# A change to a kernel

A Trainium2 kernel in raw Bass. Each change is traced through the code before it is run; then its result is given, and at the end why.

## The inputs

From the reference program:

~~~python
kernel_name = 'mk_seq_preln_d1_jaxref_r8_38cda3'
_drawn_inputs = setup_inputs
def setup_inputs(seed: int=0):
    np.random.seed(seed)
    _w = jnp.asarray
    def _L0_attn_setup():
        import jax, jax.numpy as jnp
        import numpy as np
        HEADS, D_MODEL, D_V = (16, 128, 64)
        D_K = D_MODEL // HEADS
        key = jax.random.key(seed)
        k1, k2, k3, k4, k5 = jax.random.split(key, 5)
        B, T = (2, 256)
        s = 1.0 / np.sqrt(D_MODEL)
        return {'x': jax.random.normal(k1, (B, T, D_MODEL), dtype=jnp.float32), 'Wq': jax.random.normal(k2, (D_MODEL, HEADS * D_K), dtype=jnp.float32) * s, 'Wk': jax.random.normal(k3, (D_MODEL, HEADS * D_K), dtype=jnp.float32) * s, 'Wv': jax.random.normal(k4, (D_MODEL, HEADS * D_V), dtype=jnp.float32) * s, 'Wo': jax.random.normal(k5, (HEADS * D_V, D_MODEL), dtype=jnp.float32) * (1.0 / np.sqrt(HEADS * D_V))}
    _L0_attn_in = _L0_attn_setup()
    def _L0_ffn_setup():
        import jax, jax.numpy as jnp
        import numpy as np
        NUM_EXPERTS = 8
        EXPERT_CAPACITY = 2.0
        key = jax.random.key(seed)
        k1, k2, k3, k4 = jax.random.split(key, 4)
        B, T, C, H, E = (4, 512, 128, 512, NUM_EXPERTS)
        x = jax.random.normal(k1, (B, T, C), jnp.float32)
        gate_w = jax.random.normal(k2, (C, E), jnp.float32) * 0.02
        w1 = jax.random.normal(k3, (E, C, H), jnp.float32) * 0.02
        w2 = jax.random.normal(k4, (E, H, C), jnp.float32) * 0.02
        return {'x': x, 'gate_w': gate_w, 'w1': w1, 'w2': w2}
    _L0_ffn_in = _L0_ffn_setup()
    _d = {'L0_attn_x': _L0_attn_in['x'], 'L0_attn_Wq': _L0_attn_in['Wq'], 'L0_attn_Wk': _L0_attn_in['Wk'], 'L0_attn_Wv': _L0_attn_in['Wv'], 'L0_attn_Wo': _L0_attn_in['Wo'], 'L0_ffn_gate_w': _L0_ffn_in['gate_w'], 'L0_ffn_w1': _L0_ffn_in['w1'], 'L0_ffn_w2': _L0_ffn_in['w2']}
    _x0 = _d['L0_attn_x']
    _d['L0_attn_x'] = jax.random.normal(jax.random.fold_in(jax.random.key(seed), 1), (16, 256, 128), dtype=_x0.dtype)
    del _x0
    return _d
def setup_inputs(seed=0):
    import zlib
    import numpy as np
    out = dict(_drawn_inputs(seed))
    spreads = {}
    factors = {'L0_ffn_gate_w': 5.358, 'L0_ffn_w1': 4.79, 'L0_ffn_w2': 4.711}
    for name, (base, spread) in spreads.items():
        noise = np.random.default_rng([zlib.crc32(name.encode()), seed]).standard_normal(out[name].shape)
        drawn = base * np.exp(spread * noise) if base else spread * noise
        out[name] = jnp.asarray(drawn.astype(out[name].dtype))
    for name, factor in factors.items():
        out[name] = (out[name] * factor).astype(out[name].dtype)
    return out
~~~

## The kernel

This version passes the check below. Parts that the changes do not touch are left out, as marked.

~~~python
import numpy as np
import concourse.bass as bass
from concourse import mybir
from contextlib import ExitStack
F32 = mybir.dt.float32
F32R = mybir.dt.float32r
BF16 = mybir.dt.bfloat16
U32 = mybir.dt.uint32
ALU = mybir.AluOpType
ACT = mybir.ActivationFunctionType
AX = mybir.AxisListType
P = 128
B, T, D = 16, 256, 128
TB = T // P
H, DK, DV = 16, 8, 64
HG = 4
G = H // HG
ROWS = P // HG
HALF = P // 2
UNITS = B * G
E, FF = 8, 512
CAP = 2 * T // E
HC = FF // P
EPS = 1e-5
MASKED = -1e30
RING = 2
EP = E // 2
QB = 4
LB = 2
LOADS = B // LB
LAST = B - QB
PASS = B // 2
STATIC = 10
# ... lines 34 to 39 stand in the diff
TOPS_BEHIND = {3: range(0, 6), 4: range(10, 15)}
LAST_PLACES_AT = 12
GATHERED_AT = {1: (5,), 2: (6,), 3: (7,), 8: (12,), 9: (13,), 10: (14,), 11: (15,)}
def has(index, n):
    return not isinstance(index, int) or 0 <= index < n
def await_count(engine, sem, count):
    if not isinstance(count, int) or count > 0:
        engine.wait_ge(sem, count)
# ... lines 48 to 52 left out
def f32(ap):
    return ap.bitcast(F32)
def block_kernel(nc, x, w_q, w_k, w_v, w_o, gate_w, w1, w2, out):
    x_tiles = x.rearrange("b (t p) d -> p (b t) d", p=P)
    out_tiles = out.rearrange("b (t p) d -> p (b t) d", p=P)
    with ExitStack() as ctx:
        def sb(name, shape, dt=F32, scope=ctx):
            return scope.enter_context(nc.sbuf_tensor(name, shape, dt))
        def ps(name, shape):
            return ctx.enter_context(nc.psum_tensor(name, shape, F32))
# ... lines 63 to 69 stand in the diff
        gate_sb = sb("gate_sb", [P, E])
        neg_half = sb("neg_half", [P, TB])
# ... lines 72 to 86 left out
        shifted = sb("shifted", [P, PASS * TB, E])
        total = sb("total", [P, PASS * TB])
        inv_total = sb("inv_total", [P, PASS * TB])
        probs = sb("probs", [P, TB, PASS, E])
# ... lines 91 to 93 left out
        top8 = sb("top8", [HALF, CAP // 8, 8])
        top_at = sb("top_at", [HALF, CAP // 8, 8], U32)
        tok_row = sb("tok_row", [HALF, CAP], BF16)
        tok_twice = sb("tok_twice", [HALF, 2, CAP])
        prob_twice = sb("prob_twice", [HALF, 2, CAP])
        slot_tok = sb("slot_tok", [P, EP, B])
# ... lines 100 to 106 stand in the diff
        with ExitStack() as early:
            def sa(name, shape, dt=F32):
                return sb(name, shape, dt, early)
            k_diag_even = sa("k_diag_even", [P, G, HG, T], F32R)
            k_diag = [k_diag_even, sa("k_diag_odd", [P, G, HG, T], F32R)]
            qT = [sa(f"qT{r}", [P, G, T], F32R) for r in range(RING)]
# ... lines 113 to 130 left out
            wo_sb = sa("wo_sb", [P, H * DV // P, D])
# ... lines 132 to 137 left out
            xn1 = sa("xn1", [P, TB, D])
            early_end = nc.sbuf_base
        w1_hi = sb("w1_hi", [P, E, FF], F32R)
        xin = [[sb(f"xin_hi{r}", [P, E, QB, CAP], F32R), sb(f"xin_lo{r}", [P, E, QB, CAP], F32R)] for r in range(RING)]
# ... lines 142 to 153 stand in the diff
        s0_ps = ps("s0_ps", [P, HG, P])
        s1_ps = ps("s1_ps", [P, HG, T])
        t_ps = [ps(f"t_ps{r}", [P, 512]) for r in range(RING)]
        ctx_ps = ps("ctx_ps", [P, 2, T])
        misc_ps = [ps(f"misc_ps{r}", [P, 512]) for r in range(RING)]
        pick_ps = [misc_ps[0][:, :].rearrange("p (e s) -> p e s", e=E),
                   s0_ps[:, :, :].rearrange("p i (a s) -> p (i a) s", a=2)]
        h_ps = [s1_ps[:, 2 * r:2 * r + 2, :] for r in range(RING)]
        y_ps = t_ps[1][:, :].rearrange("p (q d) -> p q d", q=QB)
        side_ps = t_ps[0]
        out_ps = ctx_ps[:, :, :].rearrange("p t (a d) -> p t a d", a=2)
        last_out_ps = [to.rearrange("p (t a d) -> p t a d", t=TB, a=2)
                       for to in (misc_ps[0][:, :], s0_ps[:, :, :].rearrange("p i q -> p (i q)"),
                                  t_ps[0][:, :], misc_ps[1][:, :])]
        last_place = [half for part in (xin_hi[0], xin_lo[0]) for half in
                      (part[:, 0:EP, :, :].rearrange("p e q s -> p e (q s)"),
                       part[:, EP:E, :, :].rearrange("p e q s -> p e (q s)"))]
# ... lines 171 to 178 stand in the diff
            return place[b % RING][:, :, :] if b < LAST else last_place[b - LAST]
        XPARTS = (0, 1, 4, 8, 12, 16)
# ... lines 181 to 208 left out
        qk_loaded = sem("qk_loaded")
# ... lines 210 to 217 left out
        filled0 = sem("filled0")
# ... lines 219 to 225 left out
        ctx_ready = sem("ctx_ready")
        wo_done = sem("wo_done")
        x1_ready = sem("x1_ready")
# ... lines 229 to 240 left out
        w2_loaded = sem("w2_loaded")
# ... lines 242 to 256 left out
        pick_done = sem("pick_done")
        xin_hi_ready = sem("xin_hi_ready")
# ... lines 259 to 264 stand in the diff
        y_lo_ready = sem("y_lo_ready")
        place_ready = sem("place_ready")
        out_done = sem("out_done")
        out_hi_added = sem("out_hi_added")
        out_ready = sem("out_ready")
        stored = sem("stored")
        QK_STORES = 16 * 8
        QK_LOADS = 16 * (1 + HG)
# ... lines 273 to 286 left out
        def at(u, units):
            return isinstance(u, int) and u in units
        block = ctx.enter_context(nc.Block())
        @block.sync
        def _(sp):
            def load_x(i):
                part = slice(XPARTS[i] * TB, XPARTS[i + 1] * TB)
                sp.dma_start(x_all[:, part, :], x_tiles[:, part, :]).then_inc(x_loaded[i], 16)
            def load_rows(b, groups, loaded, heads=range(HG)):
                sp.dma_start(f32(qT[b % RING][:, groups, :]),
                             q_rows.rearrange("(j i) r d t -> (i r d) j t", j=G)[:, groups, :]).then_inc(loaded, 16)
                for i in heads:
                    sp.dma_start(f32(k_diag[b % RING][i * ROWS:(i + 1) * ROWS, groups, i, :]),
                                 k_rows.rearrange("(j i) r d t -> i (r d) j t", j=G)[i][:, groups, :]).then_inc(loaded, 16)
            w2_parts = w2.rearrange("e (k p) c -> p e k c", p=P)
            load_x(0)
            sp.dma_start(wv_raw[:, :], w_v).then_inc(wv_loaded, 16)
            load_x(1)
            sp.dma_start(wo_sb[:, :, :], w_o.rearrange("(c p) n -> p c n", p=P)).then_inc(wo_loaded, 16)
            sp.dma_start(gate_sb[:, :], gate_w).then_inc(wo_loaded, 16)
            for b in range(B):
                sp.wait_ge(qk_hi_done, b + 1)
                await_count(sp, qk_loaded, QK_LOADS * b)
# ... lines 310 to 312 left out
                sp.wait_ge(qk_lo_done, b + 1)
# ... lines 314 to 316 left out
                sp.wait_ge(qk_stored, QK_STORES * (b + 1))
                if b < RING:
                    sp.wait_ge(zeroed[b], 3 + b)
                await_count(sp, s1_done, G * (b - 1))
# ... lines 321 to 327 left out
                if b == 4:
                    sp.dma_start(w1_raw[:, :, :], w1.rearrange("e c h -> c e h")).then_inc(w1_loaded, 16)
                if b == 6:
                    sp.dma_start(w2_first[:, :, :, :], w2_parts[:, 0:EP, :, :]).then_inc(w2_loaded, 16)
            rows = tok_rows.rearrange("(b e) s -> b (e s)", e=E)
            def store_toks(p):
                part = slice(p * HALF, (p + 1) * HALF)
                sp.wait_ge(row_ready[p], 1)
                sp.dma_start(tok_rows[part, :], tok_row[:, :]).then_inc(row_stored, 16)
                sp.wait_ge(row_stored, 16 * (p + 1))
            def load_toks(i):
                await_count(sp, pick_ready, (i - 1) * LB)
                if i < RING:
                    sp.wait_ge(qk_done, B)
                    sp.wait_ge(xT_done, B)
                    sp.wait_ge(w_lo, 3)
                sp.dma_start(toks[i % RING][:, :, :],
# ... lines 345 to 348 left out
            sp.wait_ge(ctx_done, UNITS - G)
            sp.dma_start(w2_rest[:, :, :, :], w2_parts[:, EP:E, :, :]).then_inc(w2_loaded, 16)
            for i in range(RING, LOADS // 2):
                load_toks(i)
# ... lines 353 to 361 stand in the diff
            nc.gpsimd.memset(ident[:, :], 0.0).then_inc(consts, 1)
# ... lines 363 to 367 left out
            for m in (ident, ident_bf):
# ... lines 369 to 384 left out
            def half_products():
# ... lines 386 to 394 left out
                for at in (HALF - 1, P - 1):
                    nc.gpsimd.affine_select(out=half_masks[:, 1, :], in_=half_masks[:, 1, :], compare_op=ALU.not_equal,
                                            fill=MASKED, base=-at, pattern=[[0, HALF]], channel_multiplier=1).then_inc(halves, 1)
                    nc.gpsimd.affine_select(out=half_rows[:, 1, lower], in_=half_rows[:, 1, lower], compare_op=ALU.not_equal,
                                            fill=1.0, base=-at, pattern=[[0, HALF]], channel_multiplier=1).then_inc(halves, 1)
                    nc.gpsimd.affine_select(out=half_rows[:, 1, upper], in_=half_rows[:, 1, upper], compare_op=ALU.not_equal,
                                            fill=0.0, base=-at, pattern=[[0, HALF]], channel_multiplier=1).then_inc(halves, 1)
                    pool.wait_ge(halves, 7 if at < HALF else 10)
# ... lines 403 to 412 left out
            def split_w1(e):
# ... lines 414 to 419 stand in the diff
                    if j == 1 and has(b + 2, B):
# ... lines 421 to 423 left out
                    if has(u, UNITS):
                        pool.wait_ge(inv0, u + 1)
                        await_count(pool, t_done, (u - 1) * 3)
# ... lines 427 to 430 left out
                    if has(u, UNITS):
                        pool.wait_ge(inv1, u + 1)
                        nc.gpsimd.tensor_tensor(
# ... lines 434 to 439 stand in the diff
            norm1_scale(0)
# ... lines 441 to 443 left out
            for j in range(1, G):
# ... lines 445 to 453 left out
            norm_scale(B - 2)
# ... lines 455 to 465 stand in the diff
            act.dma_start(wqk_raw[:, 1, :], w_k).then_inc(wqk_loaded, 16)
            act.wait_ge(wqk_loaded, 32)
            for w in range(2):
                nc.scalar.activation(wqk_hi[:, w, :], wqk_raw[:, w, :], ACT.Copy,
                                     scale=(DK ** -0.5 if w == 0 else 1.0)).then_inc(w_hi, 1)
            def zero_keys(r, j, done):
                act.wait_ge(consts, 4)
                nc.scalar.activation(k_diag[r][:, j, :, :].rearrange("p i t -> p (i t)"),
                                     eps_sb[:, 0:1].broadcast_to([P, HG * T]), ACT.Copy, scale=0.0).then_inc(done, 1)
            def repeat_weights():
                act.wait_ge(w_hi, 2)
                for w in range(2):
                    nc.scalar.activation(own_w_hi[:, w, :].rearrange("p (i r d) -> p i r d", i=HG, r=4),
                                         bcast(f32(wqk_hi[:, w, 0:HG * DK]).rearrange("p (i d) -> p i d", i=HG), 2, 4),
                                         ACT.Copy).then_inc(own_w, 1)
            def split_norms(b, par, source=misc_ps[0]):
                act.wait_ge(xT_done, b + 1)
                nc.scalar.activation(xT_hi[par][:, :], source[:, 0:T], ACT.Copy).then_inc(xT_hi_done, 1)
            def split_qk(b):
                act.wait_ge(qk_done, b + 1)
                await_count(act, qk_stored, QK_STORES * b)
                nc.scalar.activation(qk_hi[:, :, :], misc_ps[0][:, :].rearrange("p (a t) -> p a t", a=2),
                                     ACT.Copy).then_inc(qk_hi_done, 1)
            def copy_values(w, q, vb, source=misc_ps[0]):
                act.wait_ge(v_done, w + 1)
                await_count(act, ctx_done, w - q - G)
                nc.scalar.activation(v_sb[vb][:, q % 2, (q // 2) * 512:(q // 2 + 1) * 512],
                                     source[:, :], ACT.Copy).then_inc(v_ready, 1)
# ... lines 494 to 499 left out
            def copy_turned(w, rm):
                act.wait_ge(t_done, w * 3 + 1)
                await_count(act, ctx_done, w - 1)
                nc.scalar.activation(probT[rm][:, 0:512], t_ps[rm][:, :], ACT.Copy).then_inc(t_act, 1)
            def copy_turned_late(w, rm):
                act.wait_ge(t_done, w * 3 + 2)
                nc.scalar.activation(probT[rm][:, 512:1024], t_ps[1 - rm][:, :], ACT.Copy).then_inc(t_act, 1)
            def copy_xg(b):
                act.wait_ge(xn2_ready, b + 1)
                nc.scalar.activation(xg_hi[:, bass.ds(b * TB, TB), :], xn2[:, :, :], ACT.Copy).then_inc(xg_hi_done, 1)
            def split_w1(ep):
                pair = slice(2 * ep, 2 * ep + 2)
                if ep == 0:
                    act.wait_ge(w1_loaded, 16)
                    act.wait_ge(s1_done, UNITS - G)
                    act.wait_ge(s0_done, UNITS - G)
                nc.scalar.activation(w1_hi[:, pair, :], w1_raw[:, pair, :], ACT.Copy).then_inc(w1_hi_done, 1)
# ... lines 517 to 519 left out
            def copy_xin(b):
# ... lines 521 to 524 left out
                await_count(act, h_done, (b // QB - 1) * 16)
                nc.scalar.activation(xin_hi[b // QB % RING][:, :, b % QB, :], pick_ps[b % RING],
# ... lines 527 to 534 stand in the diff
                    act.wait_ge(ctx_done, UNITS)
                    act.wait_ge(t_done, 3 * UNITS)
                await_count(act, out_done, (m // QB - 1) * QB)
                nc.scalar.activation(y_parts[m // QB % RING][:, :, m % EP, 0, :], y_sb[m % RING][:, :, :],
                                     ACT.Copy).then_inc(y_hi_ready, 1)
            def batch(b, par):
                for j in range(G):
                    u = b * G + j
                    r1, r2, rm = (j + 1) % RING, j % RING, (j + 1) % RING
                    if has(u + 1, UNITS):
                        act.wait_ge(max0, u + 2)
                        await_count(act, normed, u * 2)
# ... lines 547 to 574 left out
            nc.scalar.activation(wv_hi[:, :], wv_raw[:, :], ACT.Copy).then_inc(w_hi, 1)
# ... lines 576 to 586 left out
            for i in range(2, HG):
                act.dma_start(f32(k_diag[0][i * ROWS:(i + 1) * ROWS, 1:G, i, :]),
                              k_rows.rearrange("(j i) r d t -> i (r d) j t", j=G)[i][:, 1:G, :]).then_inc(qk_loaded, 16)
# ... lines 590 to 593 left out
            copy_values(1, 1, 0, misc_ps[1])
            batches(act, batch)
            copy_turned(63, 1)
# ... lines 597 to 602 stand in the diff
                split_w1(ep)
            for n in range(B + 2):
# ... lines 605 to 607 left out
                if n < B:
                    if n == 0:
                        act.wait_ge(v_done, UNITS)
# ... lines 611 to 617 stand in the diff
                        gelu(n, k)
                        if k == 1:
# ... lines 620 to 625 left out
                        if n == 2 and k == 3:
                            weights(1)
                            nc.scalar.activation(holds_gelu[:, :], eps_sb[:, 0:1], ACT.Gelu)
# ... lines 629 to 633 left out
        def _(dve):
# ... lines 635 to 649 left out
            def split_qk_weights():
                dve.wait_ge(w_hi, 2)
                nc.vector.scalar_tensor_tensor(out=wqk_lo[:, 0, :], in0=wqk_raw[:, 0, :], scalar=DK ** -0.5,
                                               in1=f32(wqk_hi[:, 0, :]), op0=ALU.mult, op1=ALU.subtract).then_inc(w_lo, 1)
                nc.vector.tensor_tensor(wqk_lo[:, 1, :], wqk_raw[:, 1, :], f32(wqk_hi[:, 1, :]),
                                        ALU.subtract).then_inc(w_lo, 1)
# ... lines 656 to 688 left out
            def norm1(b):
                dve.wait_ge(rstd1_done, b + 1)
                await_count(dve, xT_done, b)
                norm(xn1, lambda tb: x_all[:, b * TB + tb, :], mv1, rstd1, xn1_ready)
            def split_norms(b, par, source=misc_ps[0]):
                dve.wait_ge(xT_hi_done, b + 1)
                nc.vector.tensor_tensor(xT_lo[par][:, :], source[:, 0:T], f32(xT_hi[par][:, :]),
                                        ALU.subtract).then_inc(xT_ready, 1)
            def split_qk(b):
                dve.wait_ge(qk_hi_done, b + 1)
                nc.vector.tensor_tensor(qk_lo[:, :, :], misc_ps[0][:, :].rearrange("p (a t) -> p a t", a=2),
                                        f32(qk_hi[:, :, :]), ALU.subtract).then_inc(qk_lo_done, 1)
            def add_x(b):
                tiles = bass.ds(b * TB, TB)
                dve.wait_ge(wo_done, (b + 1) * G)
                nc.vector.tensor_tensor(x_all[:, tiles, :], misc_ps[1][:, 0:T].rearrange("p (t d) -> p t d", t=TB),
                                        x_all[:, tiles, :], ALU.add).then_inc(x1_ready, 1)
# ... lines 706 to 759 left out
            def top_round(p, s):
                k, part = s // 3, s % 3
# ... lines 762 to 771 left out
            def tops(p):
                dve.wait_ge(found[p], CAP // 8)
# ... lines 774 to 781 left out
            def slots(p):
                dve.wait_ge(twiceT_done[p], 1)
                for to, at_ in ((slot_tok, T), (slot_prob, T + HALF)):
                    by_pair = side_ps[:, at_:at_ + HALF].rearrange("p (b ep h) -> p h ep b", b=PASS, h=2)
                    for half in range(2):
                        rows = slice(half * CAP, (half + 1) * CAP)
                        nc.vector.tensor_copy(to[rows, :, p * PASS:(p + 1) * PASS],
                                              by_pair[rows, half, :, :]).then_inc(slots_ready[p], 1)
            def picks(b):
# ... lines 791 to 795 left out
                await_count(dve, pick_done, b - 1)
# ... lines 797 to 800 left out
            def split_xin(b):
# ... lines 802 to 804 left out
                await_count(dve, h_done, (b // QB - 1) * 16)
                nc.vector.tensor_tensor(xin_lo[b // QB % RING][:, :, b % QB, :], pick_ps[b % RING],
                                        f32(xin_hi[b // QB % RING][:, :, b % QB, :]), ALU.subtract).then_inc(xin_lo_ready, 1)
# ... lines 808 to 811 left out
            def placing(b):
# ... lines 813 to 819 left out
                for ep in range(EP):
                    last = nc.vector.tensor_scalar(place_of(b)[:, ep, :], col_no[:, :],
                                                   slot_tok[:, ep, b:b + 1], None, ALU.is_equal)
                last.then_inc(place_ready, 1)
            def add_out(b):
                tiles = slice(b * TB, (b + 1) * TB)
                dve.wait_ge(out_done, b + 1)
                nc.vector.tensor_tensor(x_all[:, tiles, :], out_ps_of(b)[:, :, 0, :], x_all[:, tiles, :],
                                        ALU.add).then_inc(out_hi_added, 1)
# ... lines 829 to 834 stand in the diff
                if m == 0:
                    dve.wait_ge(normed, 2 * UNITS)
# ... lines 837 to 842 stand in the diff
                    r1, r2, rm = (j + 1) % RING, j % RING, (j + 1) % RING
# ... lines 844 to 852 left out
                    if has(u + 2, UNITS) and has(u + 1, UNITS):
                        nc.vector.tensor_copy(s0_ps[:, :, :], bcast(causal[:, :], 1, HG)).then_inc(filled0, 1)
# ... lines 855 to 926 left out
            nc.vector.tensor_tensor(wv_lo[:, :], wv_raw[:, :], f32(wv_hi[:, :]), ALU.subtract).then_inc(w_lo, 1)
# ... lines 928 to 932 left out
            nc.vector.tensor_copy(s0_ps[:, :, :], bcast(causal[:, :], 1, HG)).then_inc(filled0, 1)
# ... lines 934 to 957 left out
            for n in range(B + 2):
# ... lines 959 to 977 left out
                if LAST_PLACES_AT <= n < LAST_PLACES_AT + QB:
                    dve.wait_ge(h_done, 4 * LAST)
# ... lines 980 to 992 stand in the diff
                    take_gathered(b)
# ... lines 994 to 998 left out
                if has(b, LAST):
                    add_out(b)
                b = {4: -1, 5: 1}.get(n, n - 3)
                if has(b, LAST):
                    await_count(dve, out_done, b - 1)
                    placing(b)
            for b in range(LAST, B):
                add_out(b)
        @block.tensor
        def _(pe):
# ... lines 1009 to 1034 left out
            def first_scores(q, kb):
                nc.tensor.matmul(s0_ps[:, :, :], qT[kb][:, q, 0:P], k_diag[kb][:, q, :, 0:P], start=False, stop=True,
                                 skip_group_check=True).then_inc(s0_done, 1)
# ... lines 1038 to 1049 left out
            def turn(w, rm):
# ... lines 1051 to 1053 left out
                for f in range(2):
                    await_count(pe, *((t_act, w * 2) if f == 0 else (t_dve, w)))
# ... lines 1056 to 1067 left out
            def contexts(w, g, vb, r):
# ... lines 1069 to 1071 left out
                await_count(pe, ctx_ready, w)
# ... lines 1073 to 1106 left out
            def turn_tops(p):
                pe.wait_ge(twice_ready[p], 2)
                nc.tensor.transpose(side_ps[:, T:T + HALF], tok_twice[:, :, :].rearrange("p h s -> p (h s)"), ident[0:HALF, 0:HALF])
                nc.tensor.transpose(side_ps[:, T + HALF:T + P], prob_twice[:, :, :].rearrange("p h s -> p (h s)"),
                                    ident[0:HALF, 0:HALF]).then_inc(twiceT_done[p], 1)
            def gather(b):
# ... lines 1113 to 1115 left out
                await_count(pe, xin_lo_ready, b - 1)
# ... lines 1117 to 1121 left out
            def hidden(n, k):
                quarter = n // QB
                if k == 0:
                    if n < EP:
                        pe.wait_ge(w1_ready, 2 * n + 2)
                    pe.wait_ge(xin_hi_ready, (quarter + 1) * QB)
                    pe.wait_ge(xin_lo_ready, (quarter + 1) * QB)
                    if n == 0:
                        pe.wait_ge(exp1, UNITS)
                e = 2 * (n % EP) + k // 2
                await_count(pe, h_ready, 4 * n + k - 1)
                for c in range(2):
# ... lines 1134 to 1136 left out
                    to = h_ps[k % 2][:, c, :]
                    nc.tensor.matmul(to, w1_hi[:, e, at_], xh, start=True, stop=False)
# ... lines 1139 to 1158 stand in the diff
                    for ep in pairs:
                        last = nc.tensor.matmul(out_ps_of(b)[:, tb, :, :], place_of(b)[:, ep, tb * P:(tb + 1) * P],
                                                y_parts[b // QB % RING][:, b % QB, ep, :, :],
# ... lines 1162 to 1167 stand in the diff
                    r1, r2, rm = (j + 1) % RING, j % RING, (j + 1) % RING
                    if has(u + 1, UNITS):
                        await_count(pe, exp1, u + 1)
                        second_scores((j + 1) % G, par if j < 3 else 1 - par)
                    if has(u - 2, UNITS):
                        w, g = u - 2, (j - 2) % G
                        vb = par if j >= 2 else 1 - par
                        contexts(w, g, vb, r2)
                    if j == 2 and has(b + 2, B):
                        await_count(pe, v_ready, u + 2)
                        turn_first_norms(b + 2)
                    if j == 3 and has(b + 2, B):
                        pe.wait_ge(xT_ready, b + 3)
                        await_count(pe, v_ready, u + 2)
# ... lines 1182 to 1190 left out
                    if j == 1 and has(b - 2, B):
                        pe.wait_ge(xn2_ready, b - 1)
                        pe.wait_ge(v_ready, u + 2 if has(u + 1, UNITS) else UNITS)
                        await_count(pe, gate_ready, b - 2 if has(b - 3, B) else 0)
                        turn_norms(b - 2, misc_ps[0])
                    if has(u - 3, UNITS):
                        w, g = u - 3, (j - 3) % G
                        pe.wait_ge(ctx_ready, w + 1)
                        if g == 0:
                            await_count(pe, x1_ready, b)
# ... lines 1201 to 1205 left out
                    if at(u, (62,)):
                        gather(0)
# ... lines 1208 to 1213 stand in the diff
                        if at(u, (0,)):
                            pe.wait_ge(qk_lo_done, 2)
                        if at(u, (44,)):
                            pe.wait_ge(rounds[0], 1)
                        if j == 0:
                            await_count(pe, gate_ready, b - 2 if has(b - 3, B) else 0)
                        if j == 1:
                            await_count(pe, x2T_ready, b - 1 if has(b - 2, B) else 0)
                        if j == 2 and has(b + 2, B):
                            pe.wait_ge(xT_ready, b + 3)
# ... lines 1224 to 1234 stand in the diff
            pe.wait_ge(xT_ready, 1)
            queries_keys(0)
# ... lines 1237 to 1239 left out
            first_scores(0, 0)
            pe.wait_ge(halves, 10)
            second_scores(0, 0)
            turn_first_norms(1, misc_ps[1])
# ... lines 1244 to 1251 left out
            pe.wait_ge(qk_loaded, QK_LOADS)
            pe.wait_ge(filled0, 1)
# ... lines 1254 to 1258 left out
            pe.wait_ge(ctx_ready, 62)
# ... lines 1260 to 1265 left out
            pe.wait_ge(ctx_ready, 63)
# ... lines 1267 to 1272 left out
            pe.wait_ge(ctx_ready, 64)
            project(63, 3, 1)
            hidden(0, 3)
            pe.wait_ge(gate_ready, B - 2)
            pe.wait_ge(slots_ready[0], 4)
# ... lines 1278 to 1284 stand in the diff
                    hidden(n, 0)
                    hidden(n, 1)
# ... lines 1287 to 1289 left out
                for b in GATHERED_AMID.get(n, ()):
                    gather(b)
# ... lines 1292 to 1302 stand in the diff
                    turn_tops(1)
                if n == 3:
                    pe.wait_ge(gate_ready, B)
                    turn_probs(1, side_ps[0:HALF, 0:T])
                if n == 1:
# ... lines 1308 to 1340 stand in the diff
        arrays[f"in_{name}"] = a
        aps.append(nc.dram_tensor(f"in_{name}", a.shape, mybir.dt.from_np(a.dtype), kind="ExternalInput").ap())
    result = nc.dram_tensor("out_0", [B, T, D], F32, kind="ExternalOutput").ap()
# ... lines 1344 to 1346 left out
~~~

## The check

Each version is built for the chip and then run in the instruction-level simulator with its race detector on. The run must end, and the outputs must be finite and agree with the reference within bounds. A version can fail by a data race, a semaphore race, a deadlock, NaN or inf, wrong values, a read of memory that it has not written, or a refusal by the build. The simulator fills memory that was never written with NaN and refuses most reads of bytes that still belong to an earlier tile.

## Change 1, to the kernel above

~~~diff
--- before.py
+++ after.py
@@ -34,6 +34,7 @@
 GATHERED_AMID = {7: (8, 9)}
 GATHERED_AFTER = {7: (10, 11)}
 SPLIT_UNITS = (60, 61, 62)
+W2_UNITS = tuple(range(47, 55))
 W1_UNITS = (59, 60, 61, 62)
 TOP_UNITS = {**{u: (u - 45,) for u in range(45, 56)}, **{u: tuple(range(11 + 3 * (u - 56), 14 + 3 * (u - 56))) for u in range(56, 60)}}
 TOPS_AHEAD = {4: range(6, 10), 5: range(15, 23)}
@@ -63,7 +64,11 @@
         def sem(name):
             return ctx.enter_context(nc.semaphore(name))
         x_all = sb("x_all", [P, B * TB, D])
+        with nc.sbuf_tensor("h_raw", [P, RING, 2, QB * CAP], F32) as h_raw:
+            pass
         xg_hi = sb("xg_hi", [P, B * TB, D], F32R)
+        with nc.sbuf_tensor("y_turned", [P, RING, QB, 2 * CAP], F32) as y_turned:
+            pass
         xg_lo = sb("xg_lo", [P, B * TB, D], F32R)
         gate_logit = sb("gate_logit", [P, B * TB, E])
         ident = sb("ident", [P, P])
@@ -100,7 +105,10 @@
         slot_prob = sb("slot_prob", [P, EP, B])
         tok_no = sb("tok_no", [P, TB])
         col_no = sb("col_no", [P, T], BF16)
-        w2_first = sb("w2_first", [P, EP, HC, D])
+        with nc.sbuf_tensor("w2_first", [P, EP, HC, D], F32) as w2_first:
+            pass
+        w2_first_lo = sb("w2_first_lo", [P, EP, HC, D], F32R)
+        w2_first_hi = sb("w2_first_hi", [P, EP, HC, D], F32R)
         with nc.sbuf_tensor("w1_raw", [P, E, FF], F32) as w1_raw:
             pass
         w1_lo = sb("w1_lo", [P, E, FF], F32R)
@@ -142,12 +150,16 @@
         xin_hi, xin_lo = [pair[0] for pair in xin], [pair[1] for pair in xin]
         y_sb = [sb(f"y_sb{r}", [P, QB, D]) for r in range(RING)]
         y_parts = [sb(f"y_parts{r}", [P, QB, EP, 2, D], F32R) for r in range(RING)]
-        w2_rest = sb("w2_rest", [P, EP, HC, D])
-        hT = [sb(f"hT{r}", [P, 2, HC, QB * CAP]) for r in range(RING)]
+        with nc.sbuf_tensor("w2_rest", [P, EP, HC, D], F32) as w2_rest:
+            pass
+        w2_rest_lo = sb("w2_rest_lo", [P, EP, HC, D], F32R)
+        h_hi = sb("h_hi", [P, 4, 2, QB * CAP], F32R)
+        h_lo = sb("h_lo", [P, 4, 2, QB * CAP], F32R)
         place = [sb(f"place{r}", [P, EP, T], F32R) for r in range(RING)]
         pick = [sb(f"pick{r}", [P, TB, E * CAP], F32R) for r in range(RING)]
         toks = [sb(f"toks{r}", [P, LB, E * CAP], BF16) for r in range(RING)]
         assert nc.sbuf_base == early_end
+        w2_rest_hi = sb("w2_rest_hi", [P, EP, HC, D], F32R)
         q_rows = nc.dram_tensor("q_rows", [H, 4, DK, T], F32).ap()
         k_rows = nc.dram_tensor("k_rows", [H, 4, DK, T], F32).ap()
         tok_rows = nc.dram_tensor("tok_rows", [P, CAP], BF16).ap()
@@ -171,8 +183,13 @@
         own_w_hi, own_w_lo = [k_diag[1][:, 0, k, :].rearrange("p (w c) -> p w c", w=2) for k in range(2)]
         own_hi = k_diag[1][:, 0, 2:4, :]
         own_ps = misc_ps[1][:, :].rearrange("p (w t) -> p w t", w=2)
-        def w2_of(e):
+        yT_ps = misc_ps[1][:, :].rearrange("p (h q s) -> p h q s", h=2, q=QB)
+        def w2_hi_of(e):
+            return w2_first_hi[:, e, :, :] if e < EP else w2_rest_hi[:, e - EP, :, :]
+        def w2_raw_of(e):
             return w2_first[:, e, :, :] if e < EP else w2_rest[:, e - EP, :, :]
+        def w2_lo_of(e):
+            return w2_first_lo[:, e, :, :] if e < EP else w2_rest_lo[:, e - EP, :, :]
         def out_ps_of(b):
             return out_ps if b < LAST else last_out_ps[b - LAST]
         def place_of(b):
@@ -259,6 +276,11 @@
         xin_lo_ready = sem("xin_lo_ready")
         h_done = sem("h_done")
         h_ready = sem("h_ready")
+        h_lo_ready = sem("h_lo_ready")
+        w2_hi_done = sem("w2_hi_done")
+        w2_ready = sem("w2_ready")
+        yT_done = sem("yT_done")
+        yT_ready = sem("yT_ready")
         y_done = sem("y_done")
         y_ready = sem("y_ready")
         y_hi_ready = sem("y_hi_ready")
@@ -353,9 +375,9 @@
             store_toks(1)
             for i in range(LOADS // 2, LOADS):
                 load_toks(i)
-            with sp.Fori(0, B) as b:
+            for b in range(B):
                 sp.wait_ge(out_ready, b + 1)
-                sp.dma_start(out_tiles[:, bass.ds(b * TB, TB), :], x_all[:, bass.ds(b * TB, TB), :]).then_inc(stored, 16)
+                sp.dma_start(out_tiles[:, b * TB:(b + 1) * TB, :], x_all[:, b * TB:(b + 1) * TB, :]).then_inc(stored, 16)
             sp.wait_ge(stored, 16 * B)
         @block.gpsimd
         def _(pool):
@@ -414,6 +436,24 @@
                 pool.wait_ge(w1_hi_done, e // 2 + 1)
                 nc.gpsimd.tensor_tensor(w1_lo[:, e, :], w1_raw[:, e, :], f32(w1_hi[:, e, :]),
                                         ALU.subtract).then_inc(w1_ready, 1)
+            def split_w2(e, step):
+                if step == 0:
+                    pool.wait_ge(w2_loaded, 16)
+                    nc.gpsimd.tensor_copy(w2_first_hi[:, e, :, :], w2_first[:, e, :, :]).then_inc(w2_hi_done, 1)
+                else:
+                    pool.wait_ge(w2_hi_done, e + 1)
+                    nc.gpsimd.tensor_tensor(w2_lo_of(e), w2_raw_of(e), f32(w2_hi_of(e)),
+                                            ALU.subtract).then_inc(w2_ready, 1)
+            def split_h(n, k):
+                pool.wait_ge(h_ready, 4 * n + k + 1)
+                await_count(pool, yT_done, 2 * n - 1 + k // 2)
+                nc.gpsimd.tensor_tensor(h_lo[:, k, :, :], h_raw[:, k % RING, :, :], f32(h_hi[:, k, :, :]),
+                                        ALU.subtract).then_inc(h_lo_ready, 1)
+            def split_y(m):
+                parts = y_parts[m // QB % RING]
+                pool.wait_ge(y_hi_ready, m + 1)
+                nc.gpsimd.tensor_tensor(parts[:, :, m % EP, 1, :], y_sb[m % RING][:, :, :],
+                                        f32(parts[:, :, m % EP, 0, :]), ALU.subtract).then_inc(y_lo_ready, 1)
             def batch(b, par):
                 for j in range(G):
                     u, r = b * G + j, j % RING
@@ -434,6 +474,8 @@
                             probn[r][:, HG * P:].rearrange("p (i k) -> p i k", i=HG),
                             prob[r][:, HG * P:].rearrange("p (i k) -> p i k", i=HG),
                             bcast(inv[:, r, 1, :], 2, T), ALU.mult).then_inc(normed, 1)
+                    if at(u, W2_UNITS):
+                        split_w2(*divmod(u - W2_UNITS[0], 2))
                     if at(u, SPLIT_UNITS):
                         split_w1(u - SPLIT_UNITS[0])
             mask_shapes()
@@ -455,11 +497,14 @@
             for e in range(4, E):
                 split_w1(e)
             norm_scale(B - 1)
-            for m in range(B):
-                parts = y_parts[m // QB % RING]
-                pool.wait_ge(y_hi_ready, m + 1)
-                nc.gpsimd.tensor_tensor(parts[:, :, m % EP, 1, :], y_sb[m % RING][:, :, :],
-                                        f32(parts[:, :, m % EP, 0, :]), ALU.subtract).then_inc(y_lo_ready, 1)
+            for e in range(EP, E):
+                split_w2(e, 1)
+            for n in range(B + 1):
+                for k in range(4):
+                    if k == 2 and has(n - 2, B):
+                        split_y(n - 2)
+                    if n < B:
+                        split_h(n, k)
         @block.scalar
         def _(act):
             act.dma_start(wqk_raw[:, 0, :], w_q).then_inc(wqk_loaded, 16)
@@ -527,8 +572,15 @@
                                      ACT.Copy).then_inc(xin_hi_ready, 1)
             def gelu(n, k):
                 act.wait_ge(h_done, 4 * n + k + 1)
-                nc.scalar.activation(hT[n % RING][:, k // 2, 2 * (k % 2):2 * (k % 2) + 2, :],
-                                     h_ps[k % 2], ACT.Gelu).then_inc(h_ready, 1)
+                await_count(act, h_lo_ready, 4 * n + k - 1)
+                nc.scalar.activation(h_raw[:, k % RING, :, :], h_ps[k % 2], ACT.Gelu)
+                await_count(act, yT_done, 2 * n - 1 + k // 2)
+                nc.scalar.activation(h_hi[:, k, :, :], h_ps[k % 2], ACT.Gelu).then_inc(h_ready, 1)
+            def split_w2(e):
+                if e == EP:
+                    act.wait_ge(w2_loaded, 32)
+                    act.wait_ge(w2_hi_done, EP)
+                nc.scalar.activation(w2_hi_of(e), w2_raw_of(e), ACT.Copy).then_inc(w2_hi_done, 1)
             def split_y(m):
                 act.wait_ge(y_ready, m + 1)
                 if m == 0:
@@ -597,6 +649,8 @@
             copy_xin(2)
             copy_turned_late(63, 1)
             copy_xin(3)
+            for e in range(EP, E):
+                split_w2(e)
             nc.scalar.activation(holds_gelu[:, :], eps_sb[:, 0:1], ACT.Gelu)
             copy_xg(B - 2)
             for ep in range(len(W1_UNITS), EP):
@@ -611,7 +665,6 @@
                     if n == 1:
                         act.wait_ge(wo_done, UNITS)
                         act.wait_ge(qk_stored, QK_STORES * B)
-                    await_count(act, y_done, n - 1)
                     for k in range(4):
                         if k == 2 and has(m, B):
                             split_y(m)
@@ -829,6 +882,11 @@
                 dve.wait_ge(out_hi_added, b + 1)
                 nc.vector.tensor_tensor(x_all[:, tiles, :], out_ps_of(b)[:, :, 1, :], x_all[:, tiles, :],
                                         ALU.add).then_inc(out_ready, 1)
+            def copy_y(m):
+                dve.wait_ge(yT_done, 2 * (m + 1))
+                await_count(dve, y_done, m - 1)
+                nc.vector.tensor_copy(y_turned[:, m % RING, :, :].rearrange("p q (h s) -> p h q s", h=2),
+                                      yT_ps).then_inc(yT_ready, 1)
             def scale_y(m):
                 dve.wait_ge(slots_ready[m // QB * QB // PASS], 4)
                 dve.wait_ge(y_done, m + 1)
@@ -837,6 +895,13 @@
                 await_count(dve, y_lo_ready, m - 1)
                 chances = slot_prob[:, m % EP, m // QB * QB:(m // QB + 1) * QB]
                 nc.vector.tensor_tensor(y_sb[m % RING][:, :, :], y_ps, bcast(chances, 2, D), ALU.mult).then_inc(y_ready, 1)
+            def split_last_y():
+                m = B - 1
+                parts = y_parts[m // QB % RING]
+                dve.wait_ge(y_hi_ready, m + 1)
+                dve.wait_ge(y_lo_ready, m)
+                nc.vector.tensor_tensor(parts[:, :, m % EP, 1, :], y_sb[m % RING][:, :, :],
+                                        f32(parts[:, :, m % EP, 0, :]), ALU.subtract).then_inc(y_lo_ready, 1)
             def batch(b, par):
                 for j in range(G):
                     u = b * G + j
@@ -980,13 +1045,17 @@
                     placing(LAST + n - LAST_PLACES_AT)
                 m = n - 1
                 if has(m, B):
-                    scale_y(m)
+                    copy_y(m)
                 if n == 1:
                     copy_x2T(B - 1, side_ps)
                 if n == 3:
                     copy_probs(1, side_ps[0:HALF, 0:T])
                 for s in TOPS_BEHIND.get(n, ()):
                     top_round(1, s)
+                if has(m, B):
+                    scale_y(m)
+                if m == B - 1:
+                    split_last_y()
                 if n == 7:
                     picks(PASS + 4)
                 for b in GATHERED_AFTER.get(n, ()):
@@ -1139,20 +1208,29 @@
                     nc.tensor.matmul(to, w1_hi[:, e, at_], xl, start=False, stop=False)
                     last = nc.tensor.matmul(to, w1_lo[:, e, at_], xh, start=False, stop=True)
                 last.then_inc(h_done, 1)
-            def expert_out(m):
-                pe.wait_ge(h_ready, 4 * (m + 1))
+            def expert_out(m, half):
+                e = 2 * (m % EP) + half
+                pe.wait_ge(h_lo_ready, 4 * m + 2 * half + 2)
                 if m < EP:
-                    pe.wait_ge(w2_loaded, 16 * (m // 2 + 1))
+                    pe.wait_ge(w2_ready, e + 1)
+                if half == 0:
+                    if m == 0:
+                        pe.wait_ge(x1_ready, B)
+                    await_count(pe, yT_ready, m)
+                for c in range(HC):
+                    hi, lo = [part[:, 2 * half + c // 2, c % 2, :] for part in (h_hi, h_lo)]
+                    for w, h in ((w2_hi_of, hi), (w2_hi_of, lo), (w2_lo_of, hi)):
+                        last = nc.tensor.matmul(misc_ps[1][:, half * QB * CAP:(half + 1) * QB * CAP], w(e)[:, c, :], h,
+                                                start=(c == 0 and h is hi and w is w2_hi_of),
+                                                stop=(c == HC - 1 and w is w2_lo_of))
+                last.then_inc(yT_done, 1)
+            def turn_y(m):
+                pe.wait_ge(yT_ready, m + 1)
                 if m == 0:
                     pe.wait_ge(t_dve, UNITS)
                 await_count(pe, y_ready, m)
                 for q in range(QB):
-                    for c in range(HC):
-                        for half in range(2):
-                            last = nc.tensor.matmul(y_ps[half * CAP:(half + 1) * CAP, q, :],
-                                                    hT[m % RING][:, half, c, q * CAP:(q + 1) * CAP],
-                                                    w2_of(2 * (m % EP) + half)[:, c, :],
-                                                    start=(c == 0), stop=(c == HC - 1))
+                    last = nc.tensor.transpose(y_ps[:, q, :], y_turned[:, m % RING, q, :], ident[:, :])
                 last.then_inc(y_done, 1)
             def out_product(b, pairs):
                 for tb in range(TB):
@@ -1162,6 +1240,13 @@
                                                 start=(ep == 0 and (b < LAST or tb == 0)), stop=(ep == EP - 1),
                                                 skip_group_check=b >= LAST)
                 return last
+            def add_up(b):
+                pe.wait_ge(place_ready, b + 1)
+                pe.wait_ge(y_lo_ready, (b // QB + 1) * EP)
+                if b == 0:
+                    pe.wait_ge(ctx_ready, UNITS)
+                await_count(pe, out_ready, b)
+                out_product(b, range(EP)).then_inc(out_done, 1)
             def batch(b, par):
                 for j in range(G):
                     u = b * G + j
@@ -1208,6 +1293,11 @@
                     if at(u, (63,)):
                         gather(1)
                     if has(u + 2, UNITS):
+                        if j == 2:
+                            pe.wait_ge(qk_loaded, QK_LOADS * (b + 2))
+                        await_count(pe, filled0, u + 2)
+                        first_scores((j + 2) % G, par if j < 2 else 1 - par)
+                    if has(u + 2, UNITS):
                         w, q = u + 2, (j + 2) % G
                         xb = par if j < 2 else 1 - par
                         await_count(pe, v_ready, w)
@@ -1224,11 +1314,6 @@
                         if j == 3 and has(b + 2, B):
                             pe.wait_ge(qk_lo_done, b + 3)
                         values(q, xb)
-                    if has(u + 2, UNITS):
-                        if j == 2:
-                            pe.wait_ge(qk_loaded, QK_LOADS * (b + 2))
-                        await_count(pe, filled0, u + 2)
-                        first_scores((j + 2) % G, par if j < 2 else 1 - par)
             turn_first_norms(0)
             pe.wait_ge(w_hi, 2)
             pe.wait_ge(w_lo, 2)
@@ -1278,7 +1363,8 @@
             pe.wait_ge(xn2_ready, B - 1)
             turn_norms(B - 2, side_ps)
             gather(4)
-            for n in range(1, B + 2):
+            expert_out(0, 0)
+            for n in range(1, B + 1):
                 for b in GATHERED_AT.get(n, ()):
                     gather(b)
                 if has(n, B):
@@ -1292,11 +1378,13 @@
                 if n == 2:
                     pe.wait_ge(x2T_ready, B)
                     gate(B - 1, side_ps)
-                if has(n - 1, B):
-                    expert_out(n - 1)
+                if n == B:
+                    add_up(n - 5)
+                expert_out(n - 1, 1)
                 if has(n, B):
                     hidden(n, 2)
                     hidden(n, 3)
+                    turn_y(n - 1)
                 for b in GATHERED_AFTER.get(n, ()):
                     gather(b)
                 if n == 6:
@@ -1308,33 +1396,30 @@
                     pe.wait_ge(gate_ready, B - 1)
                     pe.wait_ge(xn2_ready, B)
                     turn_norms(B - 1, side_ps)
-                b = n - 5
-                if has(b, LAST):
-                    pe.wait_ge(place_ready, b + 1)
-                    pe.wait_ge(y_lo_ready, (b // QB + 1) * EP)
-                    if b == 0:
-                        pe.wait_ge(ctx_ready, UNITS)
-                    await_count(pe, out_ready, b)
-                    out_product(b, range(EP)).then_inc(out_done, 1)
+                if n < B and has(n - 5, LAST):
+                    add_up(n - 5)
+                if has(n, B):
+                    expert_out(n, 0)
             pe.wait_ge(xin_hi_ready, B)
             pe.wait_ge(xin_lo_ready, B)
             pe.wait_ge(slots_ready[1], 4)
             pe.wait_ge(x1_ready, B)
             pe.wait_ge(y_lo_ready, B - 1)
             pe.wait_ge(place_ready, B)
-            for b in range(LAST, B - 2):
+            for b in range(LAST, LAST + 2):
                 out_product(b, range(EP - 1))
+            turn_y(B - 1)
+            out_product(LAST + 2, range(EP - 1))
             pe.wait_ge(y_lo_ready, B)
-            for b in range(LAST, B - 2):
+            for b in range(LAST, LAST + 3):
                 out_product(b, [EP - 1]).then_inc(out_done, 1)
-            for b in range(B - 2, B):
-                out_product(b, range(EP)).then_inc(out_done, 1)
+            out_product(B - 1, range(EP)).then_inc(out_done, 1)
 INPUTS = ["L0_attn_x", "L0_attn_Wq", "L0_attn_Wk", "L0_attn_Wv", "L0_attn_Wo",
           "L0_ffn_gate_w", "L0_ffn_w1", "L0_ffn_w2"]
 def kernel(**inputs):
     import concourse.bacc as bacc
     from concourse.bass_utils import run_bass_kernel_spmd
-    nc = bacc.Bacc("TRN2", target_bir_lowering=False, num_devices=1)
+    nc = bacc.Bacc("TRN2", target_bir_lowering=False, num_devices=1, dynamic_dma_scratch_size=512)
     arrays, aps = {}, []
     for name in INPUTS:
         a = np.ascontiguousarray(inputs[name])
~~~

### Trace

1. Hunks in order.
- `W2_UNITS` = 47..54.
- `h_raw` and `y_turned` are scoped tensors freed at once, so they share bytes with `xg_hi` and `xg_lo`.
- `w2_first` aliases `w2_first_lo`; `w2_first_hi` is new.
- `w2_rest` aliases `w2_rest_lo`; `hT` gives way to `h_hi`, `h_lo`; `w2_rest_hi` lies after `early_end`.
- `yT_ps` is a view of `misc_ps[1]`; five new semaphores.
- SP: the store loop is unrolled.
- Pool: `split_w2`, `split_h`, `split_y`, and a new tail loop.
- ACT: `gelu` writes twice, `split_w2` for e = 4..7, `y_done` wait removed.
- DVE: `copy_y`, `split_last_y`, `scale_y` moved later.
- PE: `expert_out(m, half)`, `turn_y`, `add_up`, `first_scores` moved before `values`, new tail.
- `dynamic_dma_scratch_size=512`.

2. Space. The late region swaps `hT` (2 × 2·4·256·4 = 16384 B) for `h_hi` + `h_lo` (2 × 8192 B), so `assert nc.sbuf_base == early_end` still holds. Growth is `w2_first_hi` + `w2_rest_hi` = 16384 B; the scratch gives back 16384 − 512 = 15872 B. The total cannot be formed, since allocations are left out.

3. Aliases. `h_raw` has 4096 B per partition: slot 0 covers `xg_hi` tiles 0..3 (batches 0, 1), slot 1 tiles 4..7 (batches 2, 3). `y_turned` covers the same batches of `xg_lo`. The last readers are `gather(0..3)`. `hidden(0, 0)` waits `xin_hi_ready` ≥ 4 and `xin_lo_ready` ≥ 4, which follow those gathers, and `gelu(0, 0)` waits `h_done` ≥ 1. `copy_y(0)` follows by `yT_done` ≥ 2. Later gathers (4 onward) read tiles ≥ 8, outside the aliased bytes, so those reads close on the index.

4. `w2_hi_done` count. Pool: unit 47 is (e=0, step 0), 48 (0, 1), … 54 (3, 1); each step 1 waits e+1. ACT starts only after `act.wait_ge(w2_hi_done, EP)` and adds 5..8 in FIFO order, so Pool's waits of 5..8 have one meaning. `w2_ready` comes from Pool alone, 1..8. Step 1 is in place over the alias, element for element. Whether `at(u, …)` sees an integer at 47..54 depends on `batches`, which is left out; `TOP_UNITS` uses 45..59 the same way.

5. Can `w2_loaded` ≥ 16 be met by the wrong DMA? The second DMA is issued after `sp.wait_ge(ctx_done, UNITS - G)` = 60. Contexts of unit 59 need `normed` from Pool's unit 59, which comes after the `pool.wait_ge(w2_loaded, 16)` of unit 47. The second DMA is thus issued after that wait has passed. PE's old wait of 16 is gone; ACT's 32 needs both.

6. `w2_rest_lo` write by Pool over early bytes: those bytes were already taken by the DMA after `ctx_done` ≥ 60, and Pool follows through ACT's wait of 32.

7. `h_raw` ring. `gelu(n, k)` writes slot k % 2, last read by `split_h` index 4n+k−2, whose increment gives 4n+k−1: the awaited count. The first activation has no increment of its own. Pool waits `h_ready` ≥ 4n+k+1, posted on completion of the next ScalarE instruction; the Trainium skill, PSUM — Partial Sum Buffer, states that the ScalarE queue is strict FIFO and engine-attached updates fire on completion. Both read `h_ps[k % 2]` on one engine, and `hidden` waits `h_ready` ≥ 4n+k−1 before overwriting.

8. `h_hi[:, k]`, `h_lo[:, k]` reuse. The reader is `expert_out(n−1, k//2)`, giving `yT_done` = 2(n−1)+k//2+1 = 2n−1+k//2: the awaited count on ACT and Pool. For n=0, k=2 it is 0 and skipped; n=1, k=2 waits 2. Pool's earlier read of `h_hi[:, k]` precedes `h_lo_ready`, which that `expert_out` awaited.

9. Cycle on PE? Loop n: `hidden(n,0)`, `hidden(n,1)`, `expert_out(n−1,1)`, `hidden(n,2..3)`, `turn_y(n−1)`, `add_up(n−5)`, `expert_out(n,0)`. `gelu(n,0)` needs `yT_done` 2n−1 from `expert_out(n−1,0)`, at the end of loop n−1. `expert_out(n−1,1)` needs `h_lo_ready` 4n, from `hidden(n−1,3)`. `gelu(n,2)` needs 2n, issued before `hidden(n,2)`. `expert_out(n,0)` needs `h_lo_ready` 4n+2 and `yT_ready` n, from `copy_y(n−1)`, which needs `yT_done` 2n and `y_done` n−2. All look backward.

10. y chain. The definition of ACT's `m` is left out; Pool pairs `split_y(n−2)` with k == 2. `turn_y(n−1)` waits `y_ready` n−1 from `scale_y(n−2)`, which needs `y_done` n−1 and `y_lo_ready` n−3. `add_up(b)` at n=5 needs `y_lo_ready` 4: `split_y(3)` at Pool n=5, k=2, after `split_h(5,1)`; ACT's `split_y(3)` needs `y_ready` 4, after `turn_y(3)` in loop 4. At n=6, ACT `split_y(4)` waits `out_done` 0; `split_y(8)` at n=10 waits 4, from `add_up(3)` in loop 8. At n=16, `add_up(11)` needs 12, long met.

11. `y_lo_ready` total. Pool n=2..16 gives m=0..14, 15 increments; `split_last_y` waits 15 first, then adds the 16th. It needs `y_hi_ready` 16, from ACT after `scale_y(15)`, just before it on DVE. `scale_y(15)` needs `turn_y(15)`, in PE's tail after `y_lo_ready` ≥ 15 (after `turn_y(14)` in loop 15) and `place_ready` ≥ 16 (DVE n=15). No cycle shows.

12. Bank `misc_ps[1]`. First write waits `x1_ready` ≥ 16, so `add_x` is finished. Half 0 closes its group before half 1's `start`, which clears bits, not data; nothing accumulates on half 0 afterward. `copy_y(m)` waits 2(m+1); `expert_out(m+1,0)` waits `yT_ready` m+1. `last_out_ps[3]` is this bank too: `out_product(15)` comes after `turn_y(15)`, which waited `yT_ready` 16. `y_turned` slot reuse: `y_done` ≥ m−1 covers `turn_y(m−2)`.

13. Tail groups. b=12, 13, 14 sit in `misc_ps[0]`, `s0_ps`, `t_ps[0]`, one bank each. `start` only at ep=0, tb=0 clears the bank; tb=1 overwrites, and ep=3 adds. The `turn_y(15)` transposes write `t_ps[1]`, another bank. `out_done` rises in order 13..16.

14. Layout. `to[d, q·64+s]` per half; `copy_y` sets `y_turned[d, q, h·64+s]`; the transpose gives partition h·64+s, column d, as `slot_prob` expects. Chunk c uses `k = 2·half + c//2`, `c % 2`, matching the old `hT` index. The hi/lo products drop only lo·lo. Pool touches SBUF only; each DVE operation has at most one PSUM input; the transposes are fp32.

15. `first_scores` moved ahead of `values` with its own waits; `filled0` comes from DVE after unit u+1's use of `s0_ps`. The DVE lines between are left out. The removed `y_done` wait guarded `hT`, now replaced by step 8. The printed DMAs come from SP and ACT, so the small scratch serves no printed transfer.

16. Weighing. No printed line shows a fault. The riskiest new access is the write of `h_raw` without its own increment, closed by `pool.wait_ge(h_ready, 4 * n + k + 1)`; next are the aliased bytes of step 3 and the space total. The forecast is a pass.

Verdict before the run: it passes the check (chance of passing: 62 in 100).

### Result

The version passed the check.

## Why change 1 passed

A near version deadlocked:

~~~text
DeadlockException: Deadlock detected!
simulate(): machine quiescent with 7 timeline(s) still parked — deadlock:
  Core 0: DVE waits for PE, PE waits for DVE.
  The program has branches, so an instruction said to be still to come may never run.
  Core 0: DVE is stuck at I-4386 (TensorTensor, kernel.py:880): out_done (Sem212) is 2 and must be >= 3. PE I-7842 (Matmult, kernel.py:1238) would add 1, but comes 8 instructions after I-7834, where PE is stuck; 13 more instructions would add to it.
[cut]
~~~

From that version to this one:

~~~diff
--- before.py
+++ after.py
@@ -1379,7 +1379,6 @@
                     pe.wait_ge(x2T_ready, B)
                     gate(B - 1, side_ps)
-                b = n - 5
                 if n == B:
-                    add_up(b)
+                    add_up(n - 5)
                 expert_out(n - 1, 1)
                 if has(n, B):
@@ -1398,6 +1397,6 @@
                     pe.wait_ge(xn2_ready, B)
                     turn_norms(B - 1, side_ps)
-                if n < B and has(b, LAST):
-                    add_up(b)
+                if n < B and has(n - 5, LAST):
+                    add_up(n - 5)
                 if has(n, B):
                     expert_out(n, 0)
~~~

The weak place is the batch index of the late `add_up` in TensorE's tail loop. Between `expert_out(n - 1, 1)` and that call stands `for b in GATHERED_AFTER.get(n, ()): gather(b)`, with `GATHERED_AFTER = {7: (10, 11)}`. The rule is plain Python, read from the code: a `for` rebinds its name.

The near version set `b = n - 5` above that loop. At n = 7 `b` became 11, `has(11, LAST)` held (`LAST` = 12), and `add_up(11)` was emitted in place of `add_up(2)`. Its first wait, `place_ready` ≥ 12, needs a twelfth `placing` on VectorE, which the printed lines put no earlier than n = 13, since `placing(12)` and `placing(13)` at n = 12 and 13 also add to the count. VectorE first reaches `add_out(2)`, whose `dve.wait_ge(out_done, b + 1)` needs 3. Only `add_up(0)` at n = 5 and `add_up(1)` at n = 6 had run, hence "out_done (Sem212) is 2 and must be >= 3". The next increment comes 8 instructions after I-7834, which fits the 2 × 4 matmuls of `out_product`; I-7834 is likely the `place_ready` wait. The 13 further increments plus that one make 14 = 16 − 2.

This version passes `n - 5` directly, so n = 5..15 give 0..10 and n = 16 gives 11. In the earlier kernel `b = n - 5` stood after the gather loop, which protected it. The simulator pass settles nothing about the chip.

The trace in hindsight. Steps 9 and 10 came nearest: they ran `add_up(n−5)` with n itself, but never tested it against the `GATHERED_AFTER` loop, the risk the near version shows; step 16 ranked `h_raw` first.

Step 3's "Later gathers (4 onward) read tiles ≥ 8, outside the aliased bytes" holds for `y_turned` too: it has 2·4·128·4 = 4096 B, tiles 0..7; for both aliases the index closes it. Step 10's "`split_y(8)` at n=10 waits 4" matches (8//4 − 1)·4 = 4.

Steps 2, 4, 10 and 15 rested on left-out lines. The pass settles the space, the integer `u` at 47..54 and the scratch size.

To carry over. When a block is moved or folded into a helper inside an unrolled Python loop, follow each index name from its assignment to its use and check every `for` in between that rebinds it, including loops that run on only one trip.
